# A change to a kernel

A Trainium2 kernel in raw Bass. Each change is traced through the code before it is run; then its result is given, and at the end why.

## The inputs

From the reference program:

~~~python
kernel_name = 'mk_metaformer_d2_conv_nchw1024_r4_d5f992'
~~~

The reference program's inputs, by name, type and shape:

~~~text
x: float32 [4, 256, 24, 24]
L0_conv_global_token: float32 [1, 1, 64]
L0_conv_in_proj_w: float32 [256, 64]
L0_conv_conv_w: float32 [128, 4]
L0_conv_conv_b: float32 [128]
L0_conv_x_proj_w: float32 [36, 128]
L0_conv_dt_proj_w: float32 [128, 4]
L0_conv_dt_proj_b: float32 [128]
L0_conv_A_log: float32 [128, 16]
L0_conv_D: float32 [128]
L0_conv_out_proj_w: float32 [64, 128]
L0_ffn_gate_w: float32 [8, 256]
L0_ffn_w1: float32 [8, 1024, 256]
L0_ffn_w2: float32 [8, 256, 1024]
L1_conv_global_token: float32 [1, 1, 64]
L1_conv_in_proj_w: float32 [256, 64]
L1_conv_conv_w: float32 [128, 4]
L1_conv_conv_b: float32 [128]
L1_conv_x_proj_w: float32 [36, 128]
L1_conv_dt_proj_w: float32 [128, 4]
L1_conv_dt_proj_b: float32 [128]
L1_conv_A_log: float32 [128, 16]
L1_conv_D: float32 [128]
L1_conv_out_proj_w: float32 [64, 128]
L1_ffn_gate_w: float32 [8, 256]
L1_ffn_w13_weight: float32 [8, 1024, 256]
L1_ffn_w2_weight: float32 [8, 256, 512]
~~~

## The kernel

This version passes the check below. Parts that the changes do not touch are left out, as marked.

~~~python
from contextlib import ExitStack, contextmanager
import concourse.bass as bass
from concourse import mybir
F32 = mybir.dt.float32
BF16 = mybir.dt.bfloat16
U32 = mybir.dt.uint32
ALU = mybir.AluOpType
ACT = mybir.ActivationFunctionType
AX = mybir.AxisListType.X
P = 128
BATCH, SIDE = 4, 24
PIX = SIDE * SIDE
TOK = BATCH * PIX
ROWS = 4
PT = ROWS * SIDE
T = 4 * PT
NT = TOK // PT
TPB = PIX // PT
# ... lines 19 to 29 stand in the diff
PACKW = _at
@contextmanager
def semaphores(nc):
    made = []
    def new(name):
        made.append(nc.alloc_semaphore(name))
        return made[-1]
    yield new
    nc.clear_and_free_semaphores(made)
    nc.all_engine_barrier()
def wait(eng, sem, count):
    if isinstance(count, int) and count <= 0:
        return
    eng.wait_ge(sem, count)
def tile_pairs(eng, body):
    body(0)
# ... lines 46 to 58 stand in the diff
        @block.tensor
        def _(pe):
            for q in range(NB + 1):
                if q < NB:
                    wait(pe, sem["cent"], q - 1)
                    for i in range(2):
                        mm = nc.tensor.matmul(ps[:, q % 2, 0:W], ones[:], X[:, i, q * W:(q + 1) * W],
                                              start=(i == 0), stop=(i == 1))
# ... lines 67 to 73 stand in the diff
                                              start=(i == 0), stop=(i == 1))
# ... lines 75 to 164 stand in the diff
        hi = sb("hi", [P, T], BF16)
        mid = sb("mid", [P, T], BF16)
        r1 = sb("r1", [P, T])
# ... lines 168 to 214 stand in the diff
                wait(pe, sem["dbu"], g - 1)
                if n == 0:
# ... lines 217 to 329 stand in the diff
                nc.scalar.copy(hi[0:BC, :], zb_ps[0:BC, :]).then_inc(sem["hi"], 1)
            def b_mid(t):
# ... lines 332 to 337 stand in the diff
                    act.wait_ge(sem["w"], t + 1)
# ... lines 339 to 398 stand in the diff
                                               in1=zb_ps[0:BC, :], op0=ALU.mult, op1=ALU.add
# ... lines 400 to 406 stand in the diff
            def times_b(t, r, n):
                g = t * N + n
                dve.wait_ge(sem["b"], g + 1)
                if n == 0:
                    dve.wait_ge(sem["w"], t + 1)
                wait(dve, sem["scan"], g - NDBU + 1)
                nc.vector.tensor_tensor(dbu[:, n % NDBU, :], w[:, r, :], b_ps(n), ALU.mult).then_inc(sem["dbu"], 1)
            def scan(t, n, slot):
                g = t * N + n
                dve.wait_ge(sem["da"], g + 1)
                dve.wait_ge(sem["dbu"], g + 1)
                wait(dve, sem["hc"], g - N + 1)
                first = h[:, n, T - 1:T] if slot is None else carry[:, slot, n:n + 1] if isinstance(slot, int) \
# ... lines 420 to 509 stand in the diff
D = 256
HALVES = TS // P
class Chain:
    def __init__(self, eng, sem):
        self.eng, self.sem, self.n = eng, sem, 0
    def __call__(self, ins):
        self.n += 1
# ... lines 517 to 523 stand in the diff
            return ctx.enter_context(nc.sbuf_tensor(f"{L}_{name}", shape, dt))
        sem = {k: new(f"{L}_{k}") for k in
               "logit turned rows_a rows_d expo ask_e marks rank chain slots".split()}
        s_sent = [new(f"{L}_sent{k}") for k in range(2)]
        rows = sb("rows", [P, NQ, D])
# ... lines 529 to 531 left out
        one = sb("one", [P, 4, NQ])
        cnt = sb("cnt", [P, 4, E])
        steps = sb("steps", [P, 16])
# ... lines 535 to 537 left out
        block = ctx.enter_context(nc.Block())
# ... lines 539 to 544 left out
        def _(pe):
            for q in range(NQ):
                for i in range(2):
                    mm = nc.tensor.matmul(ps[:, 0, q * E:(q + 1) * E], Xn[:, i, q * P:(q + 1) * P],
                                          gate[:, i * E:(i + 1) * E], start=(i == 0), stop=(i == 1))
            mm.then_inc(sem["logit"], 1)
            for q in range(NQ):
                b = 1 + q % 4
                wait(pe, sem["rows_d"] if q % 2 else sem["rows_a"], (q - 4) // 2 + 1 if q >= 4 else 0)
                for i in range(2):
                    mm = nc.tensor.transpose(ps[:, b, i * P:(i + 1) * P], Xn[:, i, q * P:(q + 1) * P], m["ident"][:])
# ... lines 556 to 558 left out
            nc.tensor.matmul(ps[:, 5, 0:NQ * E], m["ones"][:], mp[:].rearrange(flat), start=False, stop=True)
            nc.tensor.matmul(ps[:, 6, 0:E], m["ones"][:], cnt[:, 3, :], start=True, stop=True).then_inc(sem["rank"], 1)
        @block.scalar
        def _(act):
            for q in range(0, NQ, 2):
                act.wait_ge(sem["turned"], q + 1)
                nc.scalar.copy(rows[:, q, :], ps[:, 1 + q % 4, 0:D]).then_inc(sem["rows_a"], 1)
            act.wait_ge(sem["ask_e"], 1)
            if grouped:
                nc.scalar.activation(sc[:], sc[:], ACT.Exp).then_inc(sem["expo"], 1)
            else:
                nc.scalar.activation(one[:, 1, :], one[:, 0, :], ACT.Exp).then_inc(sem["expo"], 1)
# ... lines 571 to 635 left out
            link(nc.vector.tensor_tensor_scan(cnt[:, 2, :], m["ones"][:, 0:E], cnt[:, 1, :], 0.0, ALU.mult, ALU.add))
# ... lines 637 to 663 left out
def experts(nc, m, L, w1, w2, F, gated):
    ps, ident = m["ps"], m["ident"]
    FB = F // P
    HB = FB // 2 if gated else FB
    with ExitStack() as ctx:
        new = ctx.enter_context(semaphores(nc))
        def sb(name, shape, dt=F32):
            return ctx.enter_context(nc.sbuf_tensor(f"{L}_{name}", shape, dt))
# ... lines 672 to 674 left out
        sem = {k: new(f"{L}_{k}") for k in
               "turned xt hid act up out yev".split()}
# ... lines 677 to 685 left out
        block = ctx.enter_context(nc.Block())
# ... lines 687 to 801 left out
def combine(nc, m, L):
    X, ps = m["X"], m["ps"]
    NB = 4
    with ExitStack() as ctx:
        new = ctx.enter_context(semaphores(nc))
        got = ctx.enter_context(nc.sbuf_tensor(f"{L}_got", [P, NB, 2, D], F32))
        mix = ctx.enter_context(nc.sbuf_tensor(f"{L}_mix", [P, NB, 2, D], F32))
        s_got = [new(f"{L}_got{k}") for k in range(NB)]
        sem = {k: new(f"{L}_{k}") for k in "scaled mixed turned added".split()}
        block = ctx.enter_context(nc.Block())
        @block.gpsimd
        def _(pool):
            for q in range(NQ):
                wait(pool, sem["mixed"], q - NB + 1)
                for s in range(2):
                    nc.gpsimd.indirect_dma_start(
                        out=got[:, q % NB, s, :], out_offset=None, in_=m["ys"],
                        in_offset=bass.IndirectOffsetOnAxis(ap=m["slots"][:, s, q:q + 1], axis=0)
                        ).then_inc(s_got[q % NB], 16)
        @block.scalar
        def _(act):
            for q in range(NQ):
                act.wait_ge(s_got[q % NB], 32 * (q // NB + 1))
                wait(act, sem["mixed"], q - NB + 1)
                nc.scalar.activation(mix[:, q % NB, 0, :], got[:, q % NB, 0, :], ACT.Copy,
                                     scale=m["p01"][:, 0, q:q + 1]).then_inc(sem["scaled"], 1)
        @block.vector
        def _(dve):
            for q in range(NQ + 1):
                if q < NQ:
                    dve.wait_ge(sem["scaled"], q + 1)
                    wait(dve, sem["turned"], q - NB + 1)
                    nc.vector.scalar_tensor_tensor(out=mix[:, q % NB, 1, :], in0=got[:, q % NB, 1, :],
                                                   scalar=m["p01"][:, 1, q:q + 1], in1=mix[:, q % NB, 0, :],
                                                   op0=ALU.mult, op1=ALU.add).then_inc(sem["mixed"], 1)
# ... lines 837 to 843 left out
        def _(pe):
            for q in range(NQ):
                pe.wait_ge(sem["mixed"], q + 1)
                wait(pe, sem["added"], q - 3)
                for i in range(2):
                    mm = nc.tensor.transpose(ps[:, q % 4, i * P:(i + 1) * P], mix[:, q % NB, 1, i * P:(i + 1) * P],
                                             m["ident"][:])
                mm.then_inc(sem["turned"], 1)
def program(nc, inputs, out):
    with ExitStack() as ctx:
        def sb(name, shape, dt=F32):
            return ctx.enter_context(nc.sbuf_tensor(name, shape, dt))
# ... lines 856 to 862 stand in the diff
            "sel": sb("sel", [BC, 2 * N, P], BF16),
            "mask": sb("mask", [P, 2]),
            "tri": sb("tri", [P, P]),
            "iota": sb("iota", [P, 64]),
            "slots": sb("slots", [P, 2, NQ], U32),
# ... lines 868 to 873 stand in the diff
        zero = sb("zero", [P, 2048])
        gates = sb("gates", [P, 2, 2 * E])
        s_load = [ctx.enter_context(nc.semaphore(f"load{k}")) for k in range(10)]
        s_zero = ctx.enter_context(nc.semaphore("zeroed"))
        s_one = ctx.enter_context(nc.semaphore("one"))
        s_out = ctx.enter_context(nc.semaphore("stored"))
        with nc.sbuf_tensor("sel_f", [BC, 2 * N, P], F32) as sel_f, nc.Block() as block:
            @block.sync
            def _(eng):
# ... lines 883 to 886 left out
                for s, (dst, src) in zip(s_load, loads):
                    eng.dma_start(dst, src).then_inc(s, 16)
                eng.wait_ge(s_one, 3)
                rows = 2048 // D * P
# ... lines 891 to 896 left out
                eng.wait_ge(s_zero, 16 * -(-KT * TS // rows))
            @block.vector
            def _(eng):
                nc.vector.memset(zero[:], 0.0).then_inc(s_one, 1)
                nc.vector.memset(m["ones"][:], 1.0).then_inc(s_one, 1)
                nc.vector.memset(m["ones_c"][:], 1.0 / 256).then_inc(s_one, 1)
# ... lines 903 to 909 stand in the diff
            layer_norm(nc, m, f"L{layer}t", 1e-5)
            route(nc, m, f"L{layer}r", gates[:, layer, :], layer == 1)
            experts(nc, m, f"L{layer}e", inputs[f"up{layer}"], inputs[f"down{layer}"], 1024, layer == 1)
            combine(nc, m, f"L{layer}s")
            if STAGES <= 2 * layer + 2:
                break
        with nc.Block() as block:
            @block.sync
            def _(eng):
                eng.dma_start(out, m["X"][:]).then_inc(s_out, 16)
# ... lines 920 to 939 stand in the diff
    put("A", g("A_log"))
    return a
def host_arrays(np, inputs):
# ... lines 943 to 949 stand in the diff
        sel[r, r % 32, :] = 1
    arrays["sel"] = sel
    mask = np.zeros((P, 2), np.float32)
    mask[32:, 0] = -1
    mask[64:, 1] = -1
    arrays["mask"] = mask
    arrays["tri"] = np.triu(np.ones((P, P), np.float32), 1)
    arrays["iota"] = np.tile(np.arange(64, dtype=np.float32), (P, 1))
# ... lines 958 to 968 left out
def kernel(**inputs):
# ... lines 970 to 973 left out
    arrays = host_arrays(np, inputs)
# ... lines 975 to 981 left out
~~~

## The check

Each version is built for the chip and then run in the instruction-level simulator with its race detector on. The run must end, and the outputs must be finite and agree with the reference within bounds. A version can fail by a data race, a semaphore race, a deadlock, NaN or inf, wrong values, a read of memory that it has not written, or a refusal by the build. The simulator fills memory that was never written with NaN and refuses most reads of bytes that still belong to an earlier tile.

## Change 1, to the kernel above

~~~diff
--- before.py
+++ after.py
@@ -19,11 +19,15 @@
 N = 16
 TAPS = 4
 E = 8
-NDBU, NCREP, NHC = 4, 4, 8
+NDBU, NHC = 4, 8
+CN = 4
+PAD = 2
+IMG = PAD + 2 * PIX
+EXP_LN, SILU = "natural_log_exp_and_others", "silu_and_others"
 BC = 96
 PACK = {}
 _at = 0
-for _name, _w in (("in", 512), ("bc", BC), ("out", 256), ("conv_w", 4), ("conv_b", 1), ("dt_b", 1), ("D", 1),
+for _name, _w in (("in_u", 5 * P), ("taps", 5 * P), ("in_z", 2 * P), ("bc", BC), ("out", 2 * P), ("conv_b", 1), ("dt_b", 1), ("D", 1),
                   ("A", N), ("tok", 1), ("xdt", 128), ("dtw", 128)):
     PACK[_name] = (_at, _at + _w)
     _at += _w
@@ -46,13 +50,24 @@
     with eng.Fori(1, NT // 2 - 1) as p:
         body(p)
     body(NT // 2 - 1)
-def layer_norm(nc, m, L, eps):
-    X, Xn, ps, ones = m["X"], m["Xn"], m["ps"], m["ones_c"]
-    W, NB = 384, TOK // 384
+def layer_norm(nc, m, L, eps, tok=None):
+    X, ps, ones = m["X"], m["ps"], m["ones_c"]
+    NB = 2 * BATCH
+    W = TOK // NB
+    seq = tok is not None
+    def block_of(q):
+        if seq:
+            a = (q // 2) * IMG + PAD + (q % 2) * 2 * W
+            return m["Xn"][:, a:a + 2 * W].rearrange("p (h i w) -> p i h w", i=2, w=SIDE)
+        return m["Xn"][:, 0:2 * TOK].rearrange("p (i t) -> p i t", i=2)[:, :, q * W:(q + 1) * W].rearrange(
+            "p i (h w) -> p i h w", w=SIDE)
+    def rows(v):
+        return v.rearrange("p (h w) -> p h w", w=SIDE)
+    def both(v):
+        return rows(v).unsqueeze(1).to_broadcast([P, 2, W // SIDE, SIDE])
     with ExitStack() as ctx:
         new = ctx.enter_context(semaphores(nc))
-        sem = {k: new(f"{L}_{k}") for k in
-               ("mean", "cent", "sq", "var", "ln", "rstd", "norm")}
+        sem = {k: new(f"{L}_{k}") for k in ("mean", "cent", "sq", "var", "ln", "rstd", "norm")}
         sq = ctx.enter_context(nc.sbuf_tensor(f"{L}_sq", [P, 2, 2, W], F32))
         rs = ctx.enter_context(nc.sbuf_tensor(f"{L}_rs", [P, 2, 2, W], F32))
         block = ctx.enter_context(nc.Block())
@@ -67,7 +82,7 @@
                     mm.then_inc(sem["mean"], 1)
                 if q > 0:
                     b = q - 1
-                    pe.wait_ge(sem["sq"], b + 1)
+                    pe.wait_ge(sem["sq"], 2 * b + 2)
                     wait(pe, sem["ln"], b - 1)
                     for i in range(2):
                         mm = nc.tensor.matmul(ps[:, 2 + b % 2, 0:W], ones[:], sq[:, b % 2, i, :],
@@ -75,90 +90,98 @@
                     mm.then_inc(sem["var"], 1)
         @block.vector
         def _(dve):
+            if seq:
+                for b in range(BATCH):
+                    nc.vector.memset(m["Xn"][:, b * IMG:b * IMG + 1], 0.0)
+                    nc.vector.tensor_copy(m["Xn"][:, b * IMG + 1:b * IMG + PAD], tok)
             for q in range(NB + 1):
                 if q < NB:
                     dve.wait_ge(sem["mean"], q + 1)
-                    nc.vector.tensor_tensor(Xn[:, :, q * W:(q + 1) * W], X[:, :, q * W:(q + 1) * W],
-                                            ps[:, q % 2, 0:W].unsqueeze(1).to_broadcast([P, 2, W]),
-                                            ALU.subtract).then_inc(sem["cent"], 1)
+                    nc.vector.tensor_tensor(block_of(q), X[:, :, q * W:(q + 1) * W].rearrange(
+                        "p i (h w) -> p i h w", w=SIDE), both(ps[:, q % 2, 0:W]), ALU.subtract
+                        ).then_inc(sem["cent"], 1)
                 if q > 0:
                     b = q - 1
                     dve.wait_ge(sem["rstd"], b + 1)
-                    nc.vector.tensor_tensor(Xn[:, :, b * W:(b + 1) * W], Xn[:, :, b * W:(b + 1) * W],
-                                            rs[:, b % 2, 0, :].unsqueeze(1).to_broadcast([P, 2, W]),
-                                            ALU.mult).then_inc(sem["norm"], 1)
+                    nc.vector.tensor_tensor(block_of(b), block_of(b), both(rs[:, b % 2, 0, :]), ALU.mult
+                                            ).then_inc(sem["norm"], 1)
         @block.scalar
         def _(act):
-            for q in range(NB):
-                act.wait_ge(sem["cent"], q + 1)
-                wait(act, sem["var"], q - 1)
-                nc.scalar.activation(sq[:, q % 2, :, :], Xn[:, :, q * W:(q + 1) * W], ACT.Square
-                                     ).then_inc(sem["sq"], 1)
-                act.wait_ge(sem["var"], q + 1)
-                wait(act, sem["norm"], q - 1)
-                nc.scalar.activation(rs[:, q % 2, 1, :], ps[:, 2 + q % 2, 0:W], ACT.Ln, bias=eps
-                                     ).then_inc(sem["ln"], 1)
-                act.wait_ge(sem["ln"], q + 1)
-                nc.scalar.activation(rs[:, q % 2, 0, :], rs[:, q % 2, 1, :], ACT.Exp, scale=-0.5
-                                     ).then_inc(sem["rstd"], 1)
-def softplus_steps(nc, act, pool, sem, s, one, ps, bias, u, dt, w, k):
-    def a0():
+            nc.scalar.preload_act_table_set(EXP_LN)
+            for q in range(NB + 1):
+                if q < NB:
+                    act.wait_ge(sem["cent"], q + 1)
+                    wait(act, sem["var"], q - 1)
+                    for i in range(2):
+                        nc.scalar.activation(rows(sq[:, q % 2, i, :]), block_of(q)[:, i], ACT.Square
+                                             ).then_inc(sem["sq"], 1)
+                if q > 0:
+                    b = q - 1
+                    act.wait_ge(sem["var"], b + 1)
+                    wait(act, sem["norm"], b - 1)
+                    nc.scalar.activation(rs[:, b % 2, 1, :], ps[:, 2 + b % 2, 0:W], ACT.Ln, bias=eps
+                                         ).then_inc(sem["ln"], 1)
+                    act.wait_ge(sem["ln"], b + 1)
+                    nc.scalar.activation(rs[:, b % 2, 0, :], rs[:, b % 2, 1, :], ACT.Exp, scale=-0.5
+                                         ).then_inc(sem["rstd"], 1)
+def softplus_steps(nc, act, pool, sem, s, ps, bias, u, dt, w, k):
+    def absolute():
         nc.scalar.activation(s["a"], ps, ACT.Abs, bias=bias).then_inc(sem["abs"], 1)
-    def a1():
+    def relu():
         nc.scalar.activation(s["r"], ps, ACT.Relu, bias=bias).then_inc(sem["relu"], 1)
-    def a2():
+    def decayed():
         act.wait_ge(sem["abs"], k + 1)
         nc.scalar.activation(s["e"], s["a"], ACT.Exp, scale=-1.0).then_inc(sem["e"], 1)
-    def a3():
+    def plus_one():
+        act.wait_ge(sem["e"], k + 1)
+        nc.scalar.activation(s["f"], s["e"], ACT.Identity, bias=1.0).then_inc(sem["f"], 1)
+    def minus_one():
         act.wait_ge(sem["f"], k + 1)
+        nc.scalar.activation(s["g"], s["f"], ACT.Identity, bias=-1.0).then_inc(sem["g"], 1)
+    def log():
         nc.scalar.activation(s["l"], s["f"], ACT.Ln).then_inc(sem["l"], 1)
-    def p0():
-        pool.wait_ge(sem["e"], k + 1)
-        nc.gpsimd.tensor_tensor(s["f"], s["e"], one, ALU.add).then_inc(sem["f"], 1)
-        pool.wait_ge(sem["f"], k + 1)
-        nc.gpsimd.tensor_tensor(s["g"], s["f"], one, ALU.subtract).then_inc(sem["g"], 1)
-    def p1():
-        pool.wait_ge(sem["g"], 4 * k + 1)
-        nc.gpsimd.tensor_tensor(s["g"], s["e"], s["g"], ALU.subtract).then_inc(sem["g"], 1)
+    def lost():
+        pool.wait_ge(sem["g"], k + 1)
+        nc.gpsimd.tensor_tensor(s["a"], s["e"], s["g"], ALU.subtract).then_inc(sem["sum"], 1)
+    def add_log():
+        pool.wait_ge(sem["l"], k + 1)
+        pool.wait_ge(sem["sum"], 3 * k + 1)
+        nc.gpsimd.tensor_tensor(s["e"], s["a"], s["l"], ALU.add).then_inc(sem["sum"], 1)
+    def add_relu():
         pool.wait_ge(sem["relu"], k + 1)
-        pool.wait_ge(sem["g"], 4 * k + 2)
-        nc.gpsimd.tensor_tensor(s["g"], s["g"], s["r"], ALU.add).then_inc(sem["g"], 1)
-    def p2():
-        pool.wait_ge(sem["l"], k + 1)
-        pool.wait_ge(sem["g"], 4 * k + 3)
-        nc.gpsimd.tensor_tensor(dt, s["g"], s["l"], ALU.add).then_inc(sem["g"], 1)
-        pool.wait_ge(sem["g"], 4 * k + 4)
+        pool.wait_ge(sem["sum"], 3 * k + 2)
+        nc.gpsimd.tensor_tensor(dt, s["e"], s["r"], ALU.add).then_inc(sem["sum"], 1)
+    def times_u():
+        pool.wait_ge(sem["sum"], 3 * k + 3)
         nc.gpsimd.tensor_tensor(w, dt, u, ALU.mult).then_inc(sem["w"], 1)
-    return (a0, a1, a2, a3), (p0, p1, p2)
+    return (absolute, relu, decayed, plus_one, minus_one, log), (lost, add_log, add_relu, times_u)
 def mamba(nc, m, L, wp):
     X, Xn, ps, ident = m["X"], m["Xn"], m["ps"], m["ident"]
     def par(name, rows=P):
         a, b = PACK[name]
         return wp[0:rows, a:b]
-    w_in = par("in").rearrange("p (g d) -> p g d", g=4)
+    w_z = par("in_z").rearrange("p (j d) -> p j d", j=2)
     w_out = par("out").rearrange("p (j c) -> p j c", j=2)
+    FOLDS = ((0, 1, 0), (1, 1, 1), (2, 0, 0), (3, 0, 1), (4, 0, 2))
     with ExitStack() as ctx:
         new = ctx.enter_context(semaphores(nc))
         def sb(name, shape, dt=F32):
             return ctx.enter_context(nc.sbuf_tensor(f"{L}_{name}", shape, dt))
-        NAMES = ("u_in z_in upre hist conv u zs xp abs relu e f l g w hi r1 mid parts b c dbu da scan carry "
-                 "crep hc y yz out res const cred").split()
-        sem = {k: new(f"{L}_{k}") for k in NAMES}
-        tsem = {k: new(f"{L}_tok_{k}") for k in
-                ("abs", "relu", "e", "f", "l", "g", "w")}
-        s_tok = new(f"{L}_tok")
-        s_diag = new(f"{L}_diag")
-        s_negA = new(f"{L}_negA")
-        diag = sb("diag", [P, TAPS + 1, P])
+        sem = {k: new(f"{L}_{k}") for k in
+               "u_in z_in u zs xp abs relu e f g l sum w hi r1 mid parts b dbu da scan carry hc y yz out res".split()}
+        tsem = {k: new(f"{L}_tok_{k}") for k in ("abs", "relu", "e", "f", "g", "l", "sum", "w")}
+        s_tok, s_fold, s_negA = new(f"{L}_tok"), new(f"{L}_fold"), new(f"{L}_negA")
+        s_cst = [new(f"{L}_c_stored{r}") for r in range(2)]
+        s_cld = [[new(f"{L}_c_spread{r}{k}") for k in range(N // CN)] for r in range(2)]
+        fold = sb("fold", [P, 5, P])
+        diagD = sb("diagD", [P, P])
         negA = sb("negA", [P, 2, N])
         w_dt = sb("w_dt", [P, P])
-        hist = sb("hist", [P, 2, TAPS - 1])
         carry = sb("carry", [P, 2, N])
         tok = sb("tok", [P, 16])
         ubc = sb("ubc", [P, P])
-        upre = sb("upre", [P, TAPS - 1 + T])
         u = sb("u", [P, 2, T])
-        zs = sb("zs", [P, T])
+        zs = sb("zs", [P, 2, T])
         sp = {k: sb("sp_" + k, [P, T]) for k in "arefgl"}
         dt = sb("dt", [P, 2, T])
         w = sb("w", [P, 2, T])
@@ -168,47 +191,46 @@
         parts = sb("parts", [P, 2, T], BF16)
         dbu = sb("dbu", [P, NDBU, T])
         h = sb("h", [P, N, T])
-        crep = sb("crep", [P, NCREP, T])
+        crep = sb("crep", [P, 2, N, T])
         hc = sb("hc", [P, NHC, T])
         yz = sb("yz", [P, T])
-        one_t = m["ones"][:, 0:1].to_broadcast([P, T])
+        c_rows = m["c_rows"]
         def bank(k, w=T):
             return ps[:, k, 0:w]
         def b_ps(n):
             return bank(n % 2)
-        c_ps, y_ps, ua_ps, zb_ps = bank(2), bank(5), bank(6), bank(7)
+        ua_ps, zb_ps = bank(6), bank(7)
+        y_ps = (bank(2), bank(5))
         def da_ps(n):
             return bank(3 + n % 2)
-        seq = [v.rearrange("p (h i w j) -> p h i w j", i=2, w=SIDE, j=2) for v in (upre[:, TAPS - 1:], zs[:], yz[:])]
-        def quarters(v):
-            return v.rearrange("p (j h w) -> p j h w", j=2, w=SIDE)
+        def js(v):
+            return v.rearrange("p (s j) -> p j s", j=2)
+        def column(t, img, back):
+            return Xn[:, bass.ds(t * (T // 2) + img * PAD + (PAD - back), T // 2)]
         block = ctx.enter_context(nc.Block())
         @block.tensor
         def _(pe):
-            def project_in(out, g, t, sem_out):
-                for i in range(2):
-                    for j in range(2):
-                        mm = nc.tensor.matmul(out[:, (2 * i + j) * PT:(2 * i + j + 1) * PT], w_in[:, g + j, :],
-                                              Xn[:, i, bass.ds(t * PT, PT)], start=True, stop=True)
-                mm.then_inc(sem_out, 1)
-            def u_in(t):
-                wait(pe, sem["relu"], t)
-                wait(pe, sem["abs"], t)
-                project_in(ua_ps, 0, t, sem["u_in"])
-            def z_in(t):
+            def u_in(t, img, which):
+                if 0 in which:
+                    wait(pe, sem["relu"], t)
+                for k in which:
+                    g, j, back = FOLDS[k]
+                    mm = nc.tensor.matmul(ua_ps[:, j * (T // 2):(j + 1) * (T // 2)], fold[:, g, :],
+                                          column(t, img, back), start=(k in (0, 2)), stop=(k in (1, 4)))
+                if 4 in which:
+                    mm.then_inc(sem["u_in"], 1)
+            def z_in(t, img):
                 wait(pe, sem["res"], t - 1)
-                wait(pe, sem["r1"], t + 1)
-                project_in(zb_ps, 2, t, sem["z_in"])
-            def conv(t, taps):
-                pe.wait_ge(sem["upre"], 2 * t + 2)
-                for k in taps:
-                    mm = nc.tensor.matmul(ua_ps, diag[:, k, :], upre[:, k:k + T], start=(k == 0), stop=(k == TAPS - 1))
-                if TAPS - 1 in taps:
-                    mm.then_inc(sem["conv"], 1)
-            def project_x(t, r):
+                for j in range(2):
+                    mm = nc.tensor.matmul(zb_ps[:, j * (T // 2):(j + 1) * (T // 2)], w_z[:, j, :],
+                                          column(t, img, 0), start=True, stop=True)
+                mm.then_inc(sem["z_in"], 1)
+            def project_bc(t, r):
                 pe.wait_ge(sem["u"], t + 1)
-                wait(pe, sem["zs"], 2 * t)
+                pe.wait_ge(sem["zs"], t + 1)
                 nc.tensor.matmul(zb_ps[0:BC, :], par("bc"), u[:, r, :], start=True, stop=True).then_inc(sem["xp"], 1)
+            def project_dt(t, r):
+                pe.wait_ge(sem["u"], t + 1)
                 nc.tensor.matmul(ua_ps, w_dt[:], u[:, r, :], start=True, stop=True).then_inc(sem["xp"], 1)
             def spread_b(t, r, n):
                 g = t * N + n
@@ -217,113 +239,79 @@
                     pe.wait_ge(sem["parts"], t + 1)
                 nc.tensor.matmul(b_ps(n), m["sel"][:, n, :], parts[0:BC, r, :], start=True, stop=True
                                  ).then_inc(sem["b"], 1)
-            def spread_c(t, r, n):
-                wait(pe, sem["crep"], t * N + n)
-                nc.tensor.matmul(c_ps, m["sel"][:, N + n, :], parts[0:BC, r, :], start=True, stop=True
-                                 ).then_inc(sem["c"], 1)
             def skip(t, r):
-                wait(pe, sem["yz"], t)
-                nc.tensor.matmul(y_ps, diag[:, TAPS, :], u[:, r, :], start=True, stop=False)
-            def sum_y(t, n):
+                wait(pe, sem["yz"], t - 1)
+                nc.tensor.matmul(y_ps[r], diagD[:], u[:, r, :], start=True, stop=False)
+            def sum_y(t, r, n):
                 pe.wait_ge(sem["hc"], t * N + n + 1)
-                nc.tensor.matmul(y_ps, ident[:], hc[:, n % NHC, :], start=False, stop=(n == N - 1)
+                nc.tensor.matmul(y_ps[r], ident[:], hc[:, n % NHC, :], start=False, stop=(n == N - 1)
                                  ).then_inc(sem["y"], 1)
             def project_out(t):
                 pe.wait_ge(sem["yz"], t + 1)
-                for i in range(2):
-                    for j in range(2):
-                        mm = nc.tensor.matmul(zb_ps[:, i * PT:(i + 1) * PT], w_out[:, j, :], seq[2][:, :, i, :, j],
-                                              start=(j == 0), stop=(j == 1))
+                for j in range(2):
+                    mm = nc.tensor.matmul(zb_ps[:, 0:T // 2], w_out[:, j, :], js(yz[:])[:, j, :],
+                                          start=(j == 0), stop=(j == 1))
                 mm.then_inc(sem["out"], 1)
-            pe.wait_ge(s_diag, TAPS + 2)
             nc.tensor.matmul(bank(0, P), par("xdt", 4), par("dtw", 4), start=True, stop=True).then_inc(s_tok, 1)
-            nc.tensor.matmul(bank(1, 1), w_in[:, 0, :], par("tok"), start=True, stop=True).then_inc(s_tok, 1)
-            pe.wait_ge(s_tok, 6)
+            pe.wait_ge(s_fold, 2)
+            nc.tensor.matmul(bank(1, 1), fold[:, 0, :], par("tok"), start=True, stop=True).then_inc(s_tok, 1)
+            u_in(0, 0, range(5))
+            z_in(0, 0)
+            pe.wait_ge(s_tok, 5)
             nc.tensor.matmul(bank(3, 1), w_dt[:], tok[:, 0:1], start=True, stop=True).then_inc(s_tok, 1)
             nc.tensor.matmul(bank(4, N), ubc[:], par("bc")[:, 0:N], start=True, stop=True).then_inc(s_tok, 1)
-            u_in(0)
-            conv(0, range(TAPS))
-            project_x(0, 0)
-            pe.wait_ge(s_tok, 9)
+            project_bc(0, 0)
+            project_dt(0, 0)
             spread_b(0, 0, 0)
             spread_b(0, 0, 1)
-            spread_c(0, 0, 0)
-            def tile(t, r, last):
+            def tile(t, r, img1, last):
                 first = isinstance(t, int) and t == 0
                 for n in range(N):
                     if n + 2 < N:
                         spread_b(t, r, n + 2)
                     elif not last:
                         spread_b(t + 1, 1 - r, n + 2 - N)
-                    if n + 1 < N:
-                        spread_c(t, r, n + 1)
-                    elif not last:
-                        spread_c(t + 1, 1 - r, 0)
-                    if n == 0:
-                        if not first:
-                            sum_y(t - 1, N - 1)
-                        if not last:
-                            u_in(t + 1)
-                    if n == 1:
-                        z_in(t)
-                    if n == 2 and not last:
-                        conv(t + 1, (0, 1))
-                    if n == 3 and not last:
-                        conv(t + 1, (2, 3))
-                    if n == 4:
-                        skip(t, r)
-                        sum_y(t, 0)
-                    if 5 <= n < 8:
-                        sum_y(t, 2 * n - 9)
-                        sum_y(t, 2 * n - 8)
-                    if n >= 8:
-                        sum_y(t, n - 1)
-                    if n == 6 and not last:
-                        project_x(t + 1, 1 - r)
-                    if n == 10 and not first:
+                    if n >= 2:
+                        if n == 2:
+                            skip(t, r)
+                        sum_y(t, r, n - 2)
+                    elif not first:
+                        sum_y(t - 1, 1 - r, N - 2 + n)
+                    if not last:
+                        if n < 3:
+                            u_in(t + 1, img1, ((0, 1), (2, 3), (4,))[n])
+                        if n == 3:
+                            z_in(t + 1, img1)
+                        if n == 6:
+                            project_bc(t + 1, 1 - r)
+                        if n == 7:
+                            project_dt(t + 1, 1 - r)
+                    if n == 11 and not first:
                         if not last:
                             pe.wait_ge(sem["r1"], t + 2)
-                        wait(pe, sem["zs"], 2 * t + 2)
                         project_out(t - 1)
             def pair(p):
-                tile(2 * p, 0, False)
-                tile(2 * p + 1, 1, isinstance(p, int) and p == NT // 2 - 1)
+                tile(2 * p, 0, p // (TPB // 2), False)
+                tile(2 * p + 1, 1, (p + 1) // (TPB // 2), isinstance(p, int) and p == NT // 2 - 1)
             tile_pairs(pe, pair)
-            sum_y(NT - 1, N - 1)
+            for n in (N - 2, N - 1):
+                sum_y(NT - 1, 1, n)
             pe.wait_ge(sem["res"], NT - 1)
             project_out(NT - 1)
         @block.scalar
         def _(act):
             def steps(t, r):
-                return softplus_steps(nc, act, None, sem, {k: v[:] for k, v in sp.items()}, one_t, ua_ps, par("dt_b"),
+                return softplus_steps(nc, act, None, sem, {k: v[:] for k, v in sp.items()}, ua_ps, par("dt_b"),
                                       None, None, None, t)[0]
-            def u_out(t, slot):
+            def silu(t, r):
                 act.wait_ge(sem["u_in"], t + 1)
-                wait(act, sem["conv"], t)
-                wait(act, sem["hist"], t)
-                nc.scalar.copy(upre[:, 0:TAPS - 1], hist[:, slot, :]).then_inc(sem["const"], 1)
-                for i in range(2):
-                    nc.scalar.copy(seq[0][:, :, i, :, :].rearrange("p h w j -> p j h w"),
-                                   quarters(ua_ps[:, i * 2 * PT:(i + 1) * 2 * PT])).then_inc(sem["upre"], 1)
-                act.wait_ge(sem["upre"], 2 * t + 2)
-                act.wait_ge(sem["const"], t + 1)
-                nc.scalar.copy(hist[:, 1, :], upre[:, T:T + TAPS - 1]).then_inc(sem["hist"], 1)
-            def silu_z(t):
+                wait(act, sem["y"], (t - 2) * N + 1)
+                nc.scalar.activation(js(u[:, r, :]), ua_ps.rearrange("p (j s) -> p j s", j=2), ACT.Silu,
+                                     bias=par("conv_b")).then_inc(sem["u"], 1)
                 act.wait_ge(sem["z_in"], t + 1)
-                wait(act, sem["yz"], t)
-                for i in range(2):
-                    nc.scalar.activation(seq[1][:, :, i, :, :].rearrange("p h w j -> p j h w"),
-                                         quarters(zb_ps[:, i * 2 * PT:(i + 1) * 2 * PT]), ACT.Silu
-                                         ).then_inc(sem["zs"], 1)
-            def silu_u(t, r):
-                act.wait_ge(sem["conv"], t + 1)
-                wait(act, sem["y"], (t - 2) * N + 1)
-                nc.scalar.activation(u[:, r, :], ua_ps, ACT.Silu, bias=par("conv_b")).then_inc(sem["u"], 1)
-            def dt_head(t, r):
-                act.wait_ge(sem["xp"], 2 * t + 2)
-                wait(act, sem["w"], t)
-                steps(t, r)[0]()
-                steps(t, r)[1]()
+                wait(act, sem["yz"], t - 1)
+                nc.scalar.activation(js(zs[:, r, :]), zb_ps.rearrange("p (j s) -> p j s", j=2), ACT.Silu
+                                     ).then_inc(sem["zs"], 1)
             def b_high(t):
                 act.wait_ge(sem["xp"], 2 * t + 1)
                 wait(act, sem["r1"], t)
@@ -332,6 +320,11 @@
                 act.wait_ge(sem["r1"], t + 1)
                 wait(act, sem["parts"], t)
                 nc.scalar.copy(mid[0:BC, :], r1[0:BC, :]).then_inc(sem["mid"], 1)
+            def dt_head(t, r):
+                act.wait_ge(sem["xp"], 2 * t + 2)
+                wait(act, sem["w"], t)
+                steps(t, r)[0]()
+                steps(t, r)[1]()
             def decay(t, r, n):
                 g = t * N + n
                 if n == 0:
@@ -339,60 +332,54 @@
                 wait(act, sem["scan"], g - 1)
                 nc.scalar.activation(da_ps(n), dt[:, r, :], ACT.Exp, scale=negA[:, 0, n:n + 1]
                                      ).then_inc(sem["da"], 1)
-            def copy_c(t, n):
-                g = t * N + n
-                act.wait_ge(sem["c"], g + 1)
-                wait(act, sem["hc"], g + 1 - NCREP)
-                nc.scalar.copy(crep[:, n % NCREP, :], c_ps).then_inc(sem["crep"], 1)
+            nc.scalar.preload_act_table_set(EXP_LN)
             nc.scalar.activation(negA[:, 1, :], par("A"), ACT.Exp).then_inc(s_negA, 1)
             act.wait_ge(s_negA, 1)
             nc.scalar.mul(negA[:, 0, :], negA[:, 1, :], -1.0).then_inc(s_negA, 1)
             act.wait_ge(s_tok, 2)
             nc.scalar.copy(w_dt[:], bank(0, P)).then_inc(s_tok, 1)
-            act.wait_ge(s_diag, TAPS + 2)
-            nc.scalar.copy(hist[:, 0, TAPS - 2:TAPS - 1], bank(1, 1)).then_inc(s_tok, 1)
-            nc.scalar.activation(tok[:, 0:1], bank(1, 1), ACT.Silu, bias=par("conv_b"),
-                                 scale=par("conv_w")[:, TAPS - 1:TAPS]).then_inc(s_tok, 1)
-            act.wait_ge(s_tok, 8)
-            tsteps = softplus_steps(nc, act, None, tsem, {k: tok[:, 2 + q:3 + q] for q, k in enumerate("arefgl")}, m["ones"][:, 0:1],
-                                    bank(3, 1), par("dt_b"), None, None, None, 0)[0]
-            for step in tsteps:
+            nc.scalar.preload_act_table_set(SILU)
+            nc.scalar.activation(tok[:, 0:1], bank(1, 1), ACT.Silu, bias=par("conv_b")).then_inc(s_tok, 1)
+            silu(0, 0)
+            nc.scalar.preload_act_table_set(EXP_LN)
+            b_high(0)
+            dt_head(0, 0)
+            for step in steps(0, 0)[2:]:
+                step()
+            b_mid(0)
+            act.wait_ge(s_tok, 7)
+            for step in softplus_steps(nc, act, None, tsem, {k: tok[:, 2 + q:3 + q] for q, k in enumerate("arefgl")},
+                                       bank(3, 1), par("dt_b"), None, None, None, 0)[0]:
                 step()
             act.wait_ge(s_negA, 2)
-            u_out(0, 0)
-            silu_u(0, 0)
-            b_high(0)
-            dt_head(0, 0)
-            steps(0, 0)[2]()
-            b_mid(0)
-            steps(0, 0)[3]()
-            def tile(t, r, slot, last):
+            def tile(t, r, last):
                 for n in range(N):
                     decay(t, r, n)
-                    copy_c(t, n)
-                    if n == 1 and not last:
-                        u_out(t + 1, slot)
+                    if last:
+                        continue
                     if n == 4:
-                        silu_z(t)
-                        if not last:
-                            silu_u(t + 1, 1 - r)
-                    if not last:
-                        if n == 7:
-                            b_high(t + 1)
-                            dt_head(t + 1, 1 - r)
-                        if n == 8:
-                            steps(t + 1, r)[2]()
-                        if n == 9:
-                            b_mid(t + 1)
-                        if n == 10:
-                            steps(t + 1, r)[3]()
+                        nc.scalar.preload_act_table_set(SILU)
+                        silu(t + 1, 1 - r)
+                        nc.scalar.preload_act_table_set(EXP_LN)
+                    if n == 7:
+                        b_high(t + 1)
+                    if n == 8:
+                        dt_head(t + 1, 1 - r)
+                        steps(t + 1, r)[2]()
+                    if n == 9:
+                        b_mid(t + 1)
+                        steps(t + 1, r)[3]()
+                    if n == 10:
+                        steps(t + 1, r)[4]()
+                        steps(t + 1, r)[5]()
             def pair(p):
-                tile(2 * p, 0, 1, False)
-                tile(2 * p + 1, 1, ((p + 1) % (TPB // 2) + 1) // 2, isinstance(p, int) and p == NT // 2 - 1)
+                tile(2 * p, 0, False)
+                tile(2 * p + 1, 1, isinstance(p, int) and p == NT // 2 - 1)
             tile_pairs(act, pair)
         @block.vector
         def _(dve):
-            def split_one(t):
+            def split_one(t, r, before):
+                wait(dve, s_cst[1 - r], 16 * before)
                 dve.wait_ge(sem["hi"], t + 1)
                 wait(dve, sem["parts"], t)
                 nc.vector.scalar_tensor_tensor(out=r1[0:BC, :], in0=hi[0:BC, :], scalar=m["mask"][0:BC, 0:1],
@@ -400,7 +387,7 @@
                                                ).then_inc(sem["r1"], 1)
             def split_two(t, r):
                 dve.wait_ge(sem["mid"], t + 1)
-                wait(dve, sem["c"], (t - 1) * N)
+                wait(dve, sem["b"], (t - 1) * N)
                 nc.vector.scalar_tensor_tensor(out=parts[0:BC, r, :], in0=mid[0:BC, :], scalar=m["mask"][0:BC, 1:2],
                                                in1=r1[0:BC, :], op0=ALU.mult, op1=ALU.add
                                                ).then_inc(sem["parts"], 1)
@@ -420,90 +407,111 @@
                     else carry[:, bass.ds(slot, 1), n:n + 1].rearrange("p a n -> p (a n)")
                 nc.vector.tensor_tensor_scan(h[:, n, :], da_ps(n), dbu[:, n % NDBU, :], first, ALU.mult, ALU.add
                                              ).then_inc(sem["scan"], 1)
-            def gate(t):
+            def gate(t, r):
                 dve.wait_ge(sem["y"], t * N + N)
-                dve.wait_ge(sem["zs"], 2 * t + 2)
+                dve.wait_ge(sem["zs"], t + 1)
                 wait(dve, sem["out"], t)
-                nc.vector.tensor_tensor(yz[:], zs[:], y_ps, ALU.mult).then_inc(sem["yz"], 1)
+                nc.vector.tensor_tensor(yz[:], zs[:, r, :], y_ps[r], ALU.mult).then_inc(sem["yz"], 1)
             def residual(t):
                 dve.wait_ge(sem["out"], t + 1)
-                x = X[:, :, bass.ds(t * PT, PT)]
-                nc.vector.tensor_tensor(x, x, zb_ps[:, 0:2 * PT].rearrange("p (i t) -> p i t", i=2), ALU.add
+                x = X[:, :, bass.ds(t * PT, PT)].rearrange("p i (h w) -> p i h w", w=SIDE)
+                nc.vector.tensor_tensor(x, x, zb_ps[:, 0:T // 2].rearrange("p (h i w) -> p i h w", i=2, w=SIDE), ALU.add
                                         ).then_inc(sem["res"], 1)
-            for k in range(TAPS):
-                nc.vector.tensor_scalar(diag[:, k, :], ident[:], par("conv_w")[:, k:k + 1], None, ALU.mult
-                                        ).then_inc(s_diag, 1)
-            nc.vector.tensor_scalar(diag[:, TAPS, :], ident[:], par("D"), None, ALU.mult).then_inc(s_diag, 1)
-            nc.vector.memset(hist[:, 0, :], 0.0).then_inc(s_diag, 1)
-            dve.wait_ge(s_tok, 5)
+            nc.vector.tensor_tensor(fold[:].rearrange("p g d -> p (g d)"), par("in_u"), par("taps"), ALU.mult
+                                    ).then_inc(s_fold, 1)
+            nc.vector.tensor_scalar(diagD[:], ident[:], par("D"), None, ALU.mult).then_inc(s_fold, 1)
+            dve.wait_ge(s_tok, 4)
             nc.vector.tensor_scalar(ubc[:], m["ones"][:], tok[:, 0:1], None, ALU.mult).then_inc(s_tok, 1)
-            dve.wait_ge(s_tok, 8)
+            split_one(0, 0, 0)
+            split_two(0, 0)
+            times_b(0, 0, 0)
+            dve.wait_ge(s_tok, 7)
             dve.wait_ge(tsem["w"], 1)
             nc.vector.tensor_scalar(carry[:, 0, :], bank(4, N), tok[:, 9:10], None, ALU.mult).then_inc(s_tok, 1)
-            dve.wait_ge(s_tok, 9)
-            split_one(0)
-            split_two(0, 0)
-            times_b(0, 0, 0)
-            def tile(t, r, slot, last):
+            dve.wait_ge(s_tok, 8)
+            def tile(t, r, p, slot, last):
                 for n in range(N):
                     if n + 1 < N:
                         times_b(t, r, n + 1)
                     elif not last:
                         times_b(t + 1, 1 - r, 0)
                     scan(t, n, slot)
-                    if n == 2 and not (isinstance(t, int) and t == 0):
-                        gate(t - 1)
+                    if n == 3 and not (isinstance(t, int) and t == 0):
+                        gate(t - 1, 1 - r)
                     if n == 8 and not last:
-                        split_one(t + 1)
+                        split_one(t + 1, 1 - r, p + 1)
                     if n == 10 and not last:
                         split_two(t + 1, 1 - r)
-                    if n == 12 and not (isinstance(t, int) and t == 0):
+                    if n == 13 and not (isinstance(t, int) and t == 0):
                         residual(t - 1)
             def pair(p):
-                tile(2 * p, 0, (p % (TPB // 2) + 1) // 2, False)
+                tile(2 * p, 0, p, (p % (TPB // 2) + 1) // 2, False)
                 last = isinstance(p, int) and p == NT // 2 - 1
-                tile(2 * p + 1, 1, None, last)
+                tile(2 * p + 1, 1, p, None, last)
                 if not last:
                     dve.wait_ge(sem["scan"], (2 * p + 2) * N)
                     nc.vector.tensor_copy(carry[:, 1, :], h[:, :, T - 1]).then_inc(sem["carry"], 1)
                     dve.wait_ge(sem["carry"], p + 1)
             tile_pairs(dve, pair)
-            gate(NT - 1)
+            gate(NT - 1, 1)
             residual(NT - 1)
         @block.gpsimd
         def _(pool):
             def steps(t, r):
-                return softplus_steps(nc, None, pool, sem, {k: v[:] for k, v in sp.items()}, one_t, None, None,
+                return softplus_steps(nc, None, pool, sem, {k: v[:] for k, v in sp.items()}, None, None,
                                       u[:, r, :], dt[:, r, :], w[:, r, :], t)[1]
-            def times_c(t, n):
+            def times_c(t, r, p, n):
                 g = t * N + n
+                if n % CN == 0:
+                    pool.wait_ge(s_cld[r][n // CN], 16 * (p + 1))
+                wait(pool, sem["y"], g - NHC + 1)
                 pool.wait_ge(sem["scan"], g + 1)
-                pool.wait_ge(sem["crep"], g + 1)
-                wait(pool, sem["y"], g - NHC + 1)
-                nc.gpsimd.tensor_tensor(hc[:, n % NHC, :], h[:, n, :], crep[:, n % NCREP, :], ALU.mult
+                nc.gpsimd.tensor_tensor(hc[:, n % NHC, :], h[:, n, :], crep[:, r, n, :], ALU.mult
                                         ).then_inc(sem["hc"], 1)
-            tsteps = softplus_steps(nc, None, pool, tsem, {k: tok[:, 2 + q:3 + q] for q, k in enumerate("arefgl")}, m["ones"][:, 0:1],
-                                    None, None, tok[:, 0:1], tok[:, 8:9], tok[:, 9:10], 0)[1]
-            for step in tsteps:
-                step()
             for step in steps(0, 0):
                 step()
-            def tile(t, r, last):
+            for step in softplus_steps(nc, None, pool, tsem, {k: tok[:, 2 + q:3 + q] for q, k in enumerate("arefgl")},
+                                       None, None, tok[:, 0:1], tok[:, 8:9], tok[:, 9:10], 0)[1]:
+                step()
+            def tile(t, r, p, last):
                 for n in range(N):
-                    times_c(t, n)
+                    times_c(t, r, p, n)
                     if not last:
-                        if n == 8:
+                        if n == 9:
                             steps(t + 1, 1 - r)[0]()
-                        if n == 9:
+                        if n == 10:
                             steps(t + 1, 1 - r)[1]()
                         if n == 11:
                             wait(pool, sem["da"], t * N)
+                            steps(t + 1, 1 - r)[2]()
+                        if n == 12:
                             wait(pool, sem["dbu"], t * N)
-                            steps(t + 1, 1 - r)[2]()
+                            steps(t + 1, 1 - r)[3]()
             def pair(p):
-                tile(2 * p, 0, False)
-                tile(2 * p + 1, 1, isinstance(p, int) and p == NT // 2 - 1)
+                tile(2 * p, 0, p, False)
+                tile(2 * p + 1, 1, p, isinstance(p, int) and p == NT // 2 - 1)
             tile_pairs(pool, pair)
+        @block.sync
+        def _(sp_):
+            def count(v):
+                return v if isinstance(v, int) else sp_.to_reg(v)
+            def spread_c(t, r, p):
+                spread, stored, split = count(16 * p), count(16 * (p + 1)), count(t + 1)
+                used = [count((t - 2) * N + (k + 1) * CN) for k in range(N // CN)]
+                sp_.wait_ge(sem["r1"], split)
+                for k in range(N // CN):
+                    wait(sp_, s_cld[r][k], spread)
+                sp_.dma_start(c_rows[r], r1[N:2 * N, :]).then_inc(s_cst[r], 16)
+                sp_.wait_ge(s_cst[r], stored)
+                for k in range(N // CN):
+                    wait(sp_, sem["hc"], used[k])
+                    src = c_rows[r, k * CN:(k + 1) * CN, :].rearrange("n t -> (n t)").unsqueeze(0).to_broadcast([P, CN * T])
+                    sp_.dma_start(crep[:, r, k * CN:(k + 1) * CN, :].rearrange("p n t -> p (n t)"), src
+                                  ).then_inc(s_cld[r][k], 16)
+            def pair(p):
+                spread_c(2 * p, 0, p)
+                spread_c(2 * p + 1, 1, p)
+            tile_pairs(sp_, pair)
 TS = 256
 KT = (2 * TOK + E * (TS - 1)) // TS
 NQ = TOK // P
@@ -517,7 +525,8 @@
         ins.then_inc(self.sem, 1)
         self.eng.wait_ge(self.sem, self.n)
 def route(nc, m, L, gate, grouped):
-    Xn, ps, iota = m["Xn"], m["ps"], m["iota"]
+    ps, iota = m["ps"], m["iota"]
+    Xn = m["Xn"][:, 0:2 * TOK].rearrange("p (i t) -> p i t", i=2)
     with ExitStack() as ctx:
         new = ctx.enter_context(semaphores(nc))
         def sb(name, shape, dt=F32):
@@ -856,7 +865,7 @@
         m = {
             "ps": ctx.enter_context(nc.psum_tensor("ps", [P, 8, 512], F32)),
             "X": sb("X", [P, 2, TOK]),
-            "Xn": sb("Xn", [P, 2, TOK]),
+            "Xn": sb("Xn", [P, BATCH * IMG]),
             "ident": sb("ident", [P, P]),
             "ones": sb("ones", [P, P]),
             "ones_c": sb("ones_c", [P, P]),
@@ -868,6 +877,7 @@
             "p01": sb("p01", [P, 2, NQ]),
             "tile_e": sb("tile_e", [P, KT], mybir.dt.int32),
             "xs": nc.dram_tensor("slot_rows", (KT * TS, D), F32, kind="Internal").ap(),
+            "c_rows": nc.dram_tensor("c_rows", (2, N, T), F32, kind="Internal").ap(),
             "ys": nc.dram_tensor("slot_results", (KT * TS, D), F32, kind="Internal").ap(),
         }
         wp = sb("wp", [P, 2, PACKW])
@@ -903,7 +913,8 @@
                 eng.wait_ge(s_load[2], 16)
                 nc.vector.tensor_copy(m["sel"][:], sel_f[:]).then_inc(s_one, 1)
         for layer in range(LAYERS):
-            layer_norm(nc, m, f"L{layer}c", 1e-6)
+            a, b = PACK["tok"]
+            layer_norm(nc, m, f"L{layer}c", 1e-6, wp[:, layer, a:b])
             mamba(nc, m, f"L{layer}", wp[:, layer, :])
             if STAGES <= 2 * layer + 1:
                 break
@@ -920,20 +931,23 @@
                 eng.wait_ge(s_out, 16)
 LAYERS = 2
 STAGES = 4
-def pack(np, g, j2):
+def pack(np, g):
     a = np.zeros((P, PACKW), np.float32)
     def put(name, v, r0=0, c0=0):
         a[r0:r0 + v.shape[0], PACK[name][0] + c0:PACK[name][0] + c0 + v.shape[1]] = v
     in_t = g("in_proj_w").T
+    for k, taps in enumerate(((2, 3), (0, 1), (3, None), (1, 2), (None, 0))):
+        for j, tap in enumerate(taps):
+            if tap is not None:
+                put("in_u", in_t[:, :P], 64 * j, P * k)
+                put("taps", np.tile(g("conv_w")[:, tap], (64, 1)), 64 * j, P * k)
     for j in range(2):
-        put("in", in_t[:, :P], 64 * j, P * j)
-        put("in", in_t[:, P:], 64 * j, 2 * P + P * j)
+        put("in_z", in_t[:, P:], 64 * j, P * j)
         put("out", g("out_proj_w").T, 0, P * j + 64 * j)
-    put("tok", g("global_token").reshape(64, 1))
+    put("tok", g("global_token").reshape(64, 1), 64)
     put("bc", np.tile(g("x_proj_w")[4:].T, (1, 3)))
     put("xdt", g("x_proj_w")[:4])
     put("dtw", g("dt_proj_w").T)
-    put("conv_w", g("conv_w"))
     put("conv_b", g("conv_b").reshape(P, 1))
     put("dt_b", g("dt_proj_b").reshape(P, 1))
     put("D", g("D").reshape(P, 1))
@@ -943,7 +957,7 @@
     x = np.asarray(inputs["x"]).reshape(BATCH, 64, 2, 2, PIX)
     arrays = {"x": np.ascontiguousarray(x.transpose(3, 1, 2, 0, 4)).reshape(P, 2, TOK)}
     for l in range(2):
-        arrays[f"pack{l}"] = pack(np, lambda k: np.asarray(inputs[f"L{l}_conv_{k}"]), 2)
+        arrays[f"pack{l}"] = pack(np, lambda k: np.asarray(inputs[f"L{l}_conv_{k}"]))
     arrays["ident"] = np.eye(P, dtype=np.float32)
     sel = np.zeros((BC, 2 * N, P), np.float32)
     for r in range(BC):
~~~

### Trace

**Step 1. The diff by hunk.**
- Constants: `NCREP` goes; `CN=4`, `PAD=2`, `IMG=1154` and new `PACK` fields arrive.
- `layer_norm`: 8 blocks of W=288, views into a flat `Xn`, token columns, and `sq` counted by two.
- `softplus_steps`: six ACT steps and four Pool steps, with new sems `g` and `sum`.
- `mamba` buffers: `fold`, `diagD`, `zs` [P,2,T], `crep` [P,2,16,T], and y in banks 2 and 5.
- PE: folded `u_in`, `z_in` moved a tile ahead, `project_bc` and `project_dt` split, `spread_c` removed, new prologue.
- ACT: `u_out` and `copy_c` removed, new prologue with `s_tok` 3, 4 and a wait on 7.
- DVE: `split_one` waits on `s_cst`; carry setup now follows `times_b(0,0,0)`.
- Pool: `times_c` waits on `s_cld`.
- Sync: C rows go r1 → DRAM `c_rows` → `crep`.
- `route`, `program`, `pack`: views, sizes and host packing.

**Step 2. Space.** T=384, TOK=2304, NQ=18, KT=25. `wp` is 2·2164·4 = 17312 B, X 18432, `Xn` 18464, `zero` 8192, `sel` 8192, and the other globals about 2.8 KB, for about 73.4 KB. In `mamba`, `crep` is 49152, `h` 24576, `hc` 12288, sp 9216, `dbu` 6144, and the rest brings it to about 124.2 KB. The total is about 197.6 KB against about 208 KiB, so it fits with more than 5 KiB spare. The buffers of `experts` are left out of the print.

**Step 3. layer_norm.** NB=8 and W=288. ACT increments `sq` twice per block, and PE waits on `2*b+2`. The `rs` and `sq` slots are guarded by `var, q-1` and `norm, b-1`. The token columns (`b*IMG`, `b*IMG+1`) do not overlap `block_of`, which starts at PAD. Block 7 ends at 3·1154+2+1152 = 4616, exactly the width of `Xn`.

**Step 4. The C route.** Rows 16..31 of `r1` equal `zb` because `mask[32:,0]` is the first nonzero, so they hold C in fp32. For p=0, sync waits `r1>=1`, stores, waits `s_cst[0]>=16`, then loads four groups. At p=5, t=10, it waits `s_cld[0][k]>=80` before rewriting `c_rows[0]`, and group k waits `hc>=8*16+4(k+1)`, the last read of tile 8. Can DVE overwrite `r1` during the store? `split_one(2p+1,1,p+1)` waits `s_cst[0]>=16(p+1)`, which closes it. The Trainium skill's DMA page says a DMA that reads what another wrote must wait for the full completion count; `sp_.wait_ge(s_cst[r], stored)` does so.

**Step 5. Softplus hazards.** Pool overwrites `a` in `lost` after `g>=k+1`, and that follows ACT's `e` and `f`, so `a` has been read. `add_log` overwrites `e` after `sum>=3k+1`, when both of its readers are done. `dt_head` waits `w>=t` before reusing the set. These are ordered.

**Step 6. Prologue, s_tok.** PE gives 1 (bank 0) and 2 (bank 1). ACT waits 2 and gives 3 (`w_dt`) and 4 (`tok`). DVE waits 4 and gives 5 (`ubc`). PE waits 5 and gives 6 (`bank(3,1)`) and 7 (`bank(4,N)`). ACT waits 7; DVE waits 7 and `tsem["w"]>=1`, reads `bank(4, N)` into `carry`, and gives 8. Banks 0 and 1 are reused by `spread_b` only after PE saw 5, hence after ACT's reads.

**Step 7. Who reuses bank 4?** `da_ps(1)` is `bank(4)`. ACT writes it in `decay(0,0,1)`. Is that write held until DVE's carry read has finished?
- After the token steps ACT passes `act.wait_ge(s_negA, 2)`, which only ACT's own work satisfies.
- `decay(0,0,0)` waits `sem["w"]>=1`. Pool raises that at the end of `steps(0, 0)`, which stands before its token steps, so it says nothing of `tsem["w"]`.
- `decay(0,0,1)` has g=1, and `wait(act, sem["scan"], g - 1)` has count 0, which returns at once.

ACT never waits on `s_tok` 8 or on `tsem["w"]`. In the old code PE waited `s_tok` 9 before `spread_c(0,0,0)`, and ACT's `copy_c(0)` waited on `c>=1` between the two decays; that path tied ACT to the carry. Both are removed.

DVE reads bank 4 columns 0..15, and ACT writes columns 0..383 of the same bank on the same partitions. After the token `Ln`, Pool still has `add_log`, `add_relu` and `times_u` before DVE may read, while ACT needs only one decay before writing bank 4. The order is open. The Trainium skill's PSUM page makes two engines in one bank and quadrant a collision unless semaphores separate them. If ACT writes first, the carry seed is also wrong.

**Step 8. Rest of tile 0.** Bank 3's token reads and `decay(0,0,0)` are both on ACT. From `decay(0,0,2)` on, `scan>=1` covers bank reuse. PE at n=3 calls `z_in(1)` with res count 0, so it passes. `project_bc(1)` needs `u>=2` and `zs>=2`, which ACT gives at n=4. Split and mid at n=8..10 interlock without a cycle, so tile 0 runs through.

**Step 9. Tile 1, z_in.** PE at n=3 calls `z_in(t + 1, img1)`, that is `z_in(2)`, whose line `wait(pe, sem["res"], t - 1)` asks `res>=1`. `res` 1 comes from `residual(0)`, which DVE issues at n=13 of tile 1 after `out>=1`. `out` 1 comes from `project_out(0)`, which PE issues at n=11 of the same tile, behind the blocked wait. PE therefore never gets there; ACT then blocks at n=4 on `z_in>=3`. This cycle would stop every schedule, in tile 1.

**Step 10. Other places.** `skip(t,r)` waits `yz>=t-1`, right for two y banks. `zs[:, r]` reuse waits `yz>=t-1`, also right. Folds: outputs 2s and 2s+1 use taps (2,3),(0,1) and (3,-),(1,2),(-,0) at backs 0, 1, 2, which matches a four-tap convolution, with the token at the odd slot of column 1. The registers made by `sp_.to_reg` have a limit that the print does not show.

**Step 11. Weighing.** Two faults stand. The bank 4 race lies in the prologue and first decays of tile 0 in layer 0; nothing orders its two accesses whatever the timing, so a detector that follows ordering should see it. The PE cycle through `res` is equally certain but sits in tile 1, later in the run. It would be reported first only if a hang check precedes the simulation or races are reported at the end. The forecast is a data race on bank 4 between DVE's carry read and ACT's `decay(0,0,1)`, with the deadlock as the close alternative.

Verdict before the run: it fails with a data race (chance of passing: 3 in 100).

### Result

The version failed with a data race.

~~~text
PsumBankConflict: PSUM bank conflict (core 0): DVE READ(ps) and the earlier Activation WRITE(ps) both use PSUM bank 4, partitions 0-31, and nothing orders them: the earlier instruction is Activation instruction #54 and engine DVE is only synchronized with Activation instructions through #52.
Prior Instruction I-992 : ACT Activation out=[dt.float32@ps_set+2048:[[4096, 128], [1, 384]]] in=[dt.float32@L0_dt_set:[[768, 128], [1, 384]], 0, dt.float32@L0_negA_set+1:[[32, 128], [1, 1]], 0] func=ActivationFunctionType.Exp  update:S[L0_da]++1
Current Instruction I-1421 : DVE TensorScalarPtr wait:S[L0_tok_w]>=1 out=[dt.float32@L0_carry_set:[[32, 128], [1, 16]]] in=[dt.float32@ps_set+2048:[[4096, 128], [1, 16]], dt.float32@L0_tok_set+9:[[16, 128], [1, 1]]] op0=AluOpType.mult reverse0=False op1=AluOpType.bypass reverse1=False apply_transpose=False is_tensor_scalar_addr=False is_scalar_tensor_tensor=False is_tensor_tensor_scan=False negate_second_output=False  update:S[L0_tok]++1
~~~

## Trying a fix

Step 7 found it: ACT's I-992 is `decay(0,0,1)`, DVE's I-1421 the carry read of bank 4; DVE knows ACT through #52, the write is #54. ACT must await `s_tok` 8. Step 9's cycle is mended too: `z_in` needs only `residual(t - 2)`, count `t - 1` demands a later one.

~~~diff
--- before.py
+++ after.py
@@ -221,5 +221,5 @@
                     mm.then_inc(sem["u_in"], 1)
             def z_in(t, img):
-                wait(pe, sem["res"], t - 1)
+                wait(pe, sem["res"], t - 2)
                 for j in range(2):
                     mm = nc.tensor.matmul(zb_ps[:, j * (T // 2):(j + 1) * (T // 2)], w_z[:, j, :],
@@ -353,4 +353,5 @@
                 step()
             act.wait_ge(s_negA, 2)
+            act.wait_ge(s_tok, 8)
             def tile(t, r, last):
                 for n in range(N):
~~~

ACT writes bank 4 only after the carry read; DVE reaches it without any decay, so no cycle arises. In tile t, `z_in(t + 1)` now asks `res>=t-1`, given by `residual(t-2)` in tile t-1. Bank 7's split readers are covered by `parts`, and the last tile's `project_out` by `yz`, which follows that residual on DVE. The remaining risk is a fault in later tiles or left-out waits that the first stop hid. A pass is likely. Chance of passing: 82 in 100.

The patched version passed the check.

The pass confirms that both hunks together satisfy the check, which says nothing of either alone; no chip ran it. The second hunk cures the race, but also holds `decay(0,0,0)` in bank 3, giving up its overlap with the carry; the wait before `decay(0,0,1)` would do. "`z_in` needs only `residual(t - 2)`" is false: by its own `t` it needs `residual(t - 3)`, count `t - 2`, as patched.

## Why change 1 failed

The rule comes from the Trainium skill's PSUM page: two engines in one bank and quadrant need a semaphore between them, even at different columns. Before the change, ACT's `b_mid(0)` waited `r1` 1, which DVE's `split_one(0)` gave only after the carry read, and `copy_c(0, 0)` waited `c` 1, behind PE's wait for `s_tok` 9; the change moved the carry read behind `split_one` and removed `copy_c`, so nothing held ACT until the carry was read. A chip would be harmed: a late DVE read computes the seed from decay values, and an overlap is a collision.

The trace in hindsight. Step 7 decided it: bank 4, a `scan` wait of 0, and both removed links recount correctly. Step 1 is wrong in "new sems `g` and `sum`": the old `NAMES` and `tsem` already held `g`, so only `sum` is new and the counting of `g` changed. Step 3 names its two guards in swapped order: `var` guards the `sq` slots and `norm` guards the `rs` slots. Step 10 is wrong in "outputs 2s and 2s+1 use taps (2,3),(0,1) and (3,-),(1,2),(-,0)". By `FOLDS` the first pair has j=1 and gives output 2s+1, at backs 0 and 1; the three others give 2s, at backs 0, 1, 2. None of these affects the finding.

Step 9's cycle holds by the code: `z_in(2)` asks `res` 1 before PE issues `project_out(0)`. The failing run stopped before it could show this, and the patched version lacks the cycle, since `z_in` asks `t - 2`. The first result settles that the race is met first; the pass of the patched version also shows that the register count and the unseen buffers, left open in steps 2 and 10, fit.

To carry over. When a rewrite removes a producer and its consumer from two queues (here `spread_c` and `copy_c`), list what their waits also ordered, and check each prologue read of a PSUM bank against the first loop write into it whose slot wait has count 0.
